# A change to a kernel

A Trainium2 kernel in raw Bass. Each change is traced through the code before it is run; then its result is given, and at the end why.

## The inputs

From the reference program:

~~~python
kernel_name = 'mk_decoder_preln_d1_seqx_r8_3d35d0'
~~~

The reference program's inputs, by name, type and shape:

~~~text
x: float32 [64, 128, 128]
ctx_1024: float32 [64, 120, 128]
mask_Bx1xS2x1_bk0: bool [64, 1, 120, 1]
L0_attn_W_DQ: float32 [128, 32]
L0_attn_W_UQ: float32 [32, 128]
L0_attn_W_QR: float32 [32, 64]
L0_attn_W_DKV: float32 [128, 32]
L0_attn_W_UK: float32 [32, 128]
L0_attn_W_UV: float32 [32, 128]
L0_attn_W_KR: float32 [128, 4]
L0_attn_W_O: float32 [128, 128]
L0_xattn_q1W: float32 [128, 128]
L0_xattn_w1W: float32 [128, 128]
L0_xattn_o1W: float32 [128, 128]
L0_xattn_q2W: float32 [128, 128]
L0_xattn_w2W: float32 [128, 128]
L0_xattn_o2W: float32 [128, 128]
L0_xattn_ffW1: float32 [128, 512]
L0_xattn_ffb1: float32 [512]
L0_xattn_ffW2: float32 [512, 128]
L0_xattn_ffb2: float32 [128]
L0_xattn_g1: float32 [128]
L0_xattn_b1: float32 [128]
L0_xattn_g2: float32 [128]
L0_xattn_b2: float32 [128]
L0_xattn_g3: float32 [128]
L0_xattn_b3: float32 [128]
L0_ffn_router_w: float32 [16, 128]
L0_ffn_router_b: float32 [16]
L0_ffn_expert_w: float32 [16, 128, 128]
~~~

## The kernel

This version passes the check below. Parts that the changes do not touch are left out, as marked.

~~~python
import math
from contextlib import ExitStack
import numpy as np
import concourse.bass as bass
from concourse import mybir
F32 = mybir.dt.float32
F16 = mybir.dt.float16
BF16 = mybir.dt.bfloat16
U8 = mybir.dt.uint8
ALU = mybir.AluOpType
ACT = mybir.ActivationFunctionType
AX = mybir.AxisListType.X
B, S, D = 64, 128, 128
SC = 120
H, DH, DR, DL = 16, 8, 4, 32
FF = 4 * D
E, TOPK = 16, 6
NJ, NG = 4, H // 4
NP = B // 2
QW = 4
NQ = B // QW
# ... lines 22 to 24 left out
MASKED = -2.0 ** 60
NO_LOGIT, TAKEN = -2.0 ** 126, -2.0 ** 127
SCALE_MLA = 1.0 / math.sqrt(DH + DR)
SCALE_X = float(np.float32(1.0 / math.sqrt(DH)))
P_LO = math.exp(-CLIP * SCALE_MLA)
MQ, MK, MV, MR = 0, H * DH, 2 * H * DH, 3 * H * DH
MEND = MR + H * DR + DR
# ... lines 32 to 34 left out
LEAD = 16
class Signal:
    def __init__(self, sem, base=0):
        self.sem, self.base = sem, LEAD + base
    def at(self, n):
        return self.base + n
def apart(eng):
    eng.nop(nofuse=True)
def decoder_kernel(nc, a, out):
    ctx = ExitStack()
    with ctx:
# ... lines 46 to 49 left out
        def sem(name):
            return ctx.enter_context(nc.semaphore(name))
        X = sb("X", [128, B, D])
        Y = sb("Y", [128, B, D])
# ... lines 54 to 58 left out
        cosT = sb("cosT", [128, DR])
        nsin = sb("nsin", [128, DR // 2])
        psin = sb("psin", [128, DR // 2])
        causal = sb("causal", [128, 128])
        sel32 = sb("sel32", [128, H])
# ... lines 64 to 67 left out
        nothing = sb("nothing", [128, 1])
# ... lines 69 to 72 left out
        w_mla = sb("w_mla", [128, MEND])
# ... lines 74 to 87 left out
        mask_b = sb("mask_b", [B, SC], U8)
        mask_f = sb("mask_f", [B, SC])
        maskbias = sb("maskbias", [SC, B])
# ... lines 91 to 98 left out
        xn = sb("xn", [128, 2, D])
# ... lines 100 to 105 left out
        V = sb("V", [128, 4, 16, 48])
# ... lines 107 to 111 left out
        O = sb("O", [128, 2, D])
# ... lines 113 to 124 left out
        SS = ps("SS", [128, NJ, NG, 128])
# ... lines 126 to 132 left out
        s_x = [sem(f"x_loaded{k}") for k in range(len(XB))]
        s_id, s_c, s_wd, s_w, s_w2, s_m = (sem(n) for n in
# ... lines 135 to 141 stand in the diff
        s_pad = sem("pair_buffers_padded")
        mn = ["stats", "aggr", "cent", "veps", "rstd", "xn", "xo_ps", "xo", "proj", "hi", "v", "lo", "t1", "rot",
              "rhi", "rlo", "kb", "qA_ps", "qA", "qB_ps", "qB", "k2_ps", "k2", "ST", "exp", "clip", "PV", "OT",
              "OTt", "rden", "O", "wo", "took"]
        mla = {n: Signal(sem(f"mla_{n}")) for n in mn}
        an = ["stats", "aggr", "veps", "rstd", "cent", "xn", "base", "xnT_ps", "xnT", "proj", "hi", "v", "lo",
              "qkA_ps", "qkA", "qkB_ps", "qkB", "S", "max", "mT_ps", "mT", "ST", "exp", "PV", "OT", "OTt",
              "rden", "O", "O_ps", "OTT", "wo", "took", "statsc", "aggrc", "vepsc", "rstdc", "centc", "nrm", "gain", "done"]
        pa = {n: Signal(sem(f"pair_{n}")) for n in an}
        pa.update({n: Signal(sem(f"pair_{n}"), -NP) for n in ("cxT_ps", "cxT", "nm")})
        s_ctx = [sem("ctx_loaded0"), sem("ctx_loaded1")]
# ... lines 153 to 159 stand in the diff
                if b == 0:
                    pe.wait_ge(m["qA"].sem, m["qA"].at(s + 1))
                    pe.wait_ge(m["qB"].sem, m["qB"].at(s + 1))
                    pe.wait_ge(m["k2"].sem, m["k2"].at(s + 1))
                pe.wait_ge(m["exp"].sem, m["exp"].at(4 * s + 2 * b))
# ... lines 165 to 171 left out
            def values(b):
                s = vals
                if b == 0:
                    pe.wait_ge(m["v"].sem, m["v"].at(s + 1))
                    pe.wait_ge(m["O"].sem, m["O"].at(s))
                else:
                    pe.wait_ge(m["OT"].sem, m["OT"].at(2 * s + 1))
                pe.wait_ge(m["clip"].sem, m["clip"].at(4 * s + 2 * b + 2))
                for g2 in range(2):
                    for i in range(2):
                        for c in range(4):
                            h = 8 * g2 + 2 * c + i
                            mm = pe.matmul(B2[32 * c:32 * c + 32, b * 256 + g2 * 128:b * 256 + (g2 + 1) * 128],
                                           V[:, s % 4, 8 * b + 4 * g2 + c, 16 * i:16 * i + 32],
                                           PP[s % 2][:, b, h % NJ, h // NJ, :], start=(i == 0), stop=(i == 1))
# ... lines 187 to 193 stand in the diff
                                      OT[:, c // 2, c % 2 * 128:(c % 2 + 1) * 128], id32[:])
                mm.then_inc(m["OTt"].sem, 1)
            if proj is not None:
                pe.wait_ge(m["took"].sem, m["took"].at(g - 2))
                pe.wait_ge(m["xn"].sem, m["xn"].at(proj + 1))
# ... lines 199 to 204 left out
            if split is not None:
                s = split
                pe.wait_ge(m["lo"].sem, m["lo"].at(s + 1))
                pe.wait_ge(m["rlo"].sem, m["rlo"].at(s + 1))
                for b in range(2):
                    for t in range(2):
                        for h in range(NG):
# ... lines 212 to 218 stand in the diff
                for b in range(2):
                    mm = pe.transpose(B3[:, 256 + b * 128:256 + (b + 1) * 128], O[:, b, :], id32[:])
                mm.then_inc(m["xo_ps"].sem, 1)
            if soft is not None:
                scores(1)
            if split is not None:
                s = split
                pe.wait_ge(m["kb"].sem, m["kb"].at(s + 1))
                pe.wait_ge(m["qA"].sem, m["qA"].at(s + 1))
                for b in range(2):
                    for h in range(NG):
# ... lines 230 to 236 stand in the diff
                for b in range(2):
                    mm = pe.matmul(B3[:, b * 128:(b + 1) * 128], OTT[:, b, :], w_o[:, 0, :], start=True, stop=True)
                mm.then_inc(m["wo"].sem, 1)
            if vals is not None:
                values(1)
# ... lines 242 to 248 stand in the diff
                pe.matmul(PB[:, 1, 0:MEND], xnT[:, 1, :], w_mla[:], start=True, stop=True)
                if split is not None:
# ... lines 251 to 257 stand in the diff
                act.wait_ge(m["ST"].sem, m["ST"].at(2 * s + b + 1))
                act.wait_ge(m["PV"].sem, m["PV"].at(2 * s - 2))
                for u in range(2):
                    act.activation(PP[s % 2][:, b, 2 * u:2 * u + 2].rearrange("k j g q -> k (j g q)"),
                                   SS[:, 2 * u:2 * u + 2].rearrange("k j g q -> k (j g q)"),
                                   ACT.Exp, scale=SCALE_MLA).then_inc(m["exp"].sem, 1)
            def take(b):
                s = vals
                act.wait_ge(m["PV"].sem, m["PV"].at(2 * s + b + 1))
                act.wait_ge(m["OTt"].sem, m["OTt"].at(s))
                act.activation(OT[:, b, :], B2[:, b * 256:(b + 1) * 256], ACT.Copy).then_inc(m["OT"].sem, 1)
            if split is not None:
# ... lines 270 to 276 left out
                act.wait_ge(m["PV"].sem, m["PV"].at(2 * s - 6))
# ... lines 278 to 294 left out
                act.wait_ge(m["proj"].sem, m["proj"].at(min(g + 2, NP)))
# ... lines 296 to 299 left out
            if split is not None:
                s = split
                act.wait_ge(m["k2_ps"].sem, m["k2_ps"].at(s + 1))
                act.activation(mQKT[:, s % 2, :, 2].rearrange("r b g k -> r b (g k)"),
                               B0h.rearrange("r b g k -> r b (g k)"), ACT.Copy).then_inc(m["k2"].sem, 1)
            if soft is not None:
# ... lines 306 to 312 stand in the diff
                z = PP[s % 2][:, i // 2, i % 2 * 2:i % 2 * 2 + 2].rearrange("k j g q -> k (j g) q")
                v.scalar_tensor_tensor(z, z, P_LO, causal[:].unsqueeze(1).broadcast_to([128, 2 * NG, 128]),
                                       ALU.max, ALU.min).then_inc(m["clip"].sem, 1)
            if split is not None:
                s = split
# ... lines 318 to 321 left out
                v.wait_ge(m["proj"].sem, m["proj"].at(s + 1))
# ... lines 323 to 325 left out
                v.tensor_tensor(y2[:, :, :, 1], xp[:, :, :, 0], sinw[:, 1], ALU.mult).then_inc(m["t1"].sem, 1)
            if norm is not None:
                s = norm
                if 2 * s in XB:
                    v.wait_ge(s_x[XB.index(2 * s)], 16)
                v.wait_ge(m["aggr"].sem, m["aggr"].at(s))
# ... lines 332 to 338 stand in the diff
                ot = B2[:].rearrange("t (h r) -> t h r", r=16)
# ... lines 340 to 342 left out
                v.tensor_tensor(O[:].rearrange("t b (h d) -> t (b h) d", d=DH), ot[:, :, 0:DH],
                                rden[:].unsqueeze(2).broadcast_to([128, 2 * H, DH]), ALU.mult
                                ).then_inc(m["O"].sem, 1)
            if norm is not None:
                s = norm
                v.wait_ge(m["stats"].sem, m["stats"].at(s + 1))
                v.wait_ge(m["xn"].sem, m["xn"].at(s))
# ... lines 350 to 366 left out
            if vals is not None:
                clip(vals, 3)
# ... lines 369 to 380 stand in the diff
                po.wait_ge(m["t1"].sem, m["t1"].at(s + 1))
                po.wait_ge(m["rlo"].sem, m["rlo"].at(s))
                po.tensor_tensor(rr, rt1, rt2, ALU.add).then_inc(m["rot"].sem, 1)
                po.wait_ge(m["rot"].sem, m["rot"].at(s + 1))
                po.wait_ge(m["k2_ps"].sem, m["k2_ps"].at(s))
                qr = rr[:, :, 0:H, :]
                kr = rr[:, :, H:H + 1, :].broadcast_to([128, 2, H, DR])
                d0, d1 = slice(DH, DQK), slice(DQK + DH, ROWS_MLA)
                po.tensor_copy(mQK[:, :, 0, :, d0], qr)
                po.tensor_copy(mQK[:, :, 1, :, d0], kr).then_inc(m["rhi"].sem, 1)
                po.wait_ge(m["rhi"].sem, m["rhi"].at(s + 1))
                po.tensor_tensor(mQK[:, :, 0, :, d1], qr, mQK[:, :, 0, :, d0], ALU.subtract)
                po.tensor_tensor(mQK[:, :, 1, :, d1], kr, mQK[:, :, 1, :, d0], ALU.subtract
                                 ).then_inc(m["rlo"].sem, 1)
                po.wait_ge(m["hi"].sem, m["hi"].at(s + 1))
                po.tensor_copy(mQK[:, :, 2, :, DQK:ROWS_MLA], mQK[:, :, 1, :, 0:DQK])
                po.wait_ge(m["lo"].sem, m["lo"].at(s + 1))
                po.wait_ge(m["rlo"].sem, m["rlo"].at(s + 1))
                po.tensor_copy(mQK[:, :, 2, :, 0:DQK], mQK[:, :, 1, :, DQK:ROWS_MLA]).then_inc(m["kb"].sem, 1)
            if norm is not None:
                s = norm
                po.wait_ge(m["aggr"].sem, m["aggr"].at(s + 1))
                po.wait_ge(m["xo_ps"].sem, m["xo_ps"].at(s))
                po.tensor_tensor(xn[:], X[:, 2 * s:2 * s + 2, :], mv[:, :, 0:1].broadcast_to([128, 2, D]),
                                 ALU.subtract).then_inc(m["cent"].sem, 1)
                po.wait_ge(m["rstd"].sem, m["rstd"].at(s))
                po.tensor_scalar(veps[:], mv[:, :, 1], LN_EPS, None, ALU.add).then_inc(m["veps"].sem, 1)
                po.wait_ge(m["veps"].sem, m["veps"].at(s + 1))
                po.tensor_tensor(rstd[:], veps[:], neghalf[:, 0:2], ALU.pow).then_inc(m["rstd"].sem, 1)
                po.wait_ge(m["cent"].sem, m["cent"].at(s + 1))
# ... lines 411 to 419 stand in the diff
            return SC if cross else S
        def pe_pair(pe, p4, cross, norm, proj, score, soft, vals, tran, outp, part):
            p = p4 % 2
            def slot(i):
                if score is not None:
# ... lines 425 to 431 left out
                    elif i == 2:
                        pe.wait_ge(pa["qkB"].sem, pa["qkB"].at(score + 1))
                if soft is not None:
                    bt, ut = ST_HALVES[i]
                    nkt = keys(cross(0))
                    pe.wait_ge(pa["exp"].sem, pa["exp"].at(4 * soft + i))
                    if i == 0:
                        pe.wait_ge(pa["mT"].sem, pa["mT"].at(soft + 1))
# ... lines 440 to 453 left out
                            mm.then_inc(pa["S"].sem, 1)
# ... lines 455 to 465 left out
            def values(b):
                s = vals
                nk = keys(cross(-1))
                if b == 0:
                    pe.wait_ge(pa["v"].sem, pa["v"].at(s + 1))
                    pe.wait_ge(pa["exp"].sem, pa["exp"].at(4 * s + 4))
                    pe.wait_ge(pa["O"].sem, pa["O"].at(s))
                else:
                    pe.wait_ge(pa["OT"].sem, pa["OT"].at(2 * s + 1))
                for g2 in range(2):
                    for i in range(2):
                        for c in range(4):
                            h = 8 * g2 + 2 * c + i
                            mm = pe.matmul(B2[32 * c:32 * c + 32, b * 256 + g2 * 128:b * 256 + (g2 + 1) * 128],
                                           V[0:nk, (p4 + 3) % 4, 8 * b + 4 * g2 + c, 16 * i:16 * i + 32],
                                           PP[1 - p][0:nk, b, h % NJ, h // NJ, :], start=(i == 0), stop=(i == 1))
                mm.then_inc(pa["PV"].sem, 1)
            def rows():
                if norm is not None:
                    s = norm
                    pe.wait_ge(pa["xn"].sem, pa["xn"].at(s + 1))
                    pe.wait_ge(pa["took"].sem, pa["took"].at(s - 5))
# ... lines 488 to 491 left out
            if part != 1:
# ... lines 493 to 499 left out
                if proj is not None:
                    s = proj
                    pe.wait_ge(pa["xnT"].sem, pa["xnT"].at(s + 1))
                    pe.wait_ge(pa["qkB"].sem, pa["qkB"].at(s))
# ... lines 504 to 513 left out
                    mm.then_inc(pa["proj"].sem, 1)
                if outp is not None:
                    s = outp
                    pe.wait_ge(pa["OTT"].sem, pa["OTT"].at(s + 1))
                    pe.wait_ge(pa["took"].sem, pa["took"].at(s))
# ... lines 519 to 523 left out
            if part != 0:
                if tran is not None:
                    s = tran
                    pe.wait_ge(pa["O"].sem, pa["O"].at(s + 1))
# ... lines 528 to 571 left out
                        pe.wait_ge(pa["took"].sem, pa["took"].at(outp + 1))
# ... lines 573 to 575 left out
        def act_pair(act, p4, cross, norm, proj, score, soft, vals, tran, outp, part):
# ... lines 577 to 582 left out
                    act.wait_ge(pa["PV"].sem, pa["PV"].at(2 * s - 2))
# ... lines 584 to 588 left out
                                   ).then_inc(pa["exp"].sem, 1)
                else:
                    act.activation(o, src, ACT.Exp, scale=SCALE_X).then_inc(pa["exp"].sem, 1)
            def take(b):
                s = vals
                act.wait_ge(pa["PV"].sem, pa["PV"].at(2 * s + b + 1))
# ... lines 595 to 600 left out
                    act.wait_ge(pa["proj"].sem, pa["proj"].at(s))
# ... lines 602 to 607 left out
                    act.wait_ge(pa["proj"].sem, pa["proj"].at(s + 1))
# ... lines 609 to 615 left out
                    act.wait_ge(pa["PV"].sem, pa["PV"].at(2 * s - 6))
# ... lines 617 to 621 left out
            if part != 0:
# ... lines 623 to 639 left out
                    act.wait_ge(pa["proj"].sem, pa["proj"].at(s))
# ... lines 641 to 651 left out
                if proj is not None:
# ... lines 653 to 655 left out
                    act.activation(QKT[:, p, 1].rearrange("r t g k -> r (t g k)"),
                                   B0h.rearrange("r t g k -> r (t g k)"), ACT.Copy).then_inc(pa["qkB"].sem, 1)
        def dve_pair(v, p4, cross, norm, proj, score, soft, vals, tran, outp, part):
# ... lines 659 to 662 left out
                v.wait_ge(pa["S"].sem, pa["S"].at(4 * s + i + 1))
# ... lines 664 to 667 left out
            if part != 1:
                if tran is not None:
                    s = tran
                    v.wait_ge(pa["OTt"].sem, pa["OTt"].at(s + 1))
                    v.wait_ge(pa["O"].sem, pa["O"].at(s))
# ... lines 673 to 676 left out
                    v.tensor_tensor(O[:].rearrange("t b (d h) -> t b h d", d=DH),
                                    ot[:, :, 0:DH].rearrange("t (b h) d -> t b h d", b=2),
                                    rden[:].rearrange("t (b h o) -> t b h o", b=2, o=1).broadcast_to([128, 2, H, DH]),
                                    ALU.mult).then_inc(pa["O"].sem, 1)
# ... lines 681 to 689 left out
                if outp is not None:
# ... lines 691 to 693 left out
                    v.wait_ge(pa["done"].sem, pa["done"].at(s - 1))
                    if not cross(-3):
                        v.wait_ge(pa["base"].sem, pa["base"].at(s + 1))
                    apart(v)
                    v.tensor_tensor(r0[:, 1 - p], B3[:, 0:256].rearrange("t (b d) -> t b d", b=2),
                                    Y[:, bass.ds(i0, 2), :], ALU.add).then_inc(pa["took"].sem, 1)
                if score is not None:
                    top(1)
                if norm is not None and not cross(3):
                    s = norm
                    v.wait_ge(pa["stats"].sem, pa["stats"].at(s + 1))
                    v.wait_ge(pa["xn"].sem, pa["xn"].at(s))
# ... lines 706 to 726 left out
            if part != 0:
                if outp is not None:
                    s = outp
                    v.wait_ge(pa["took"].sem, pa["took"].at(s + 1))
# ... lines 731 to 751 left out
        def pool_pair(po, p4, cross, norm, proj, score, soft, vals, tran, outp, part):
            p = p4 % 2
            def rsqrt(var, t, r, n, done, used, ve, rs):
                po.wait_ge(pa[done].sem, pa[done].at(n + 1))
# ... lines 756 to 761 left out
            if part != 1:
                if norm is not None and not cross(3):
# ... lines 764 to 766 left out
                    po.wait_ge(pa["base"].sem, pa["base"].at(s))
                    apart(po)
                    po.tensor_tensor(xn[:], X[:, bass.ds(2 * s, 2), :], mv[:, :, 0:1].broadcast_to([128, 2, D]),
                                     ALU.subtract).then_inc(pa["cent"].sem, 1)
                    rsqrt(mv[:, :, 1], veps, rstd, s, "aggr", "xn", "veps", "rstd")
                    po.wait_ge(pa["cent"].sem, pa["cent"].at(s + 1))
# ... lines 773 to 781 stand in the diff
                    po.wait_ge(pa["xnT_ps"].sem, pa["xnT_ps"].at(s))
                    apart(po)
                    po.tensor_copy(xn[:], Y[:, bass.ds(2 * (s - NP), 2), :]).then_inc(pa["xn"].sem, 1)
                if proj is not None and cross(2):
                    s = proj
                    po.wait_ge(pa["S"].sem, pa["S"].at(4 * s - 4))
# ... lines 788 to 793 stand in the diff
                    i0 = 2 * (s - NP) if cross(-3) else 2 * s
# ... lines 795 to 808 left out
                    po.tensor_tensor(Y[:, bass.ds(i0, 2), :], r, gb[:, 2 * k + 1:2 * k + 2, :].broadcast_to([128, 2, D]),
                                     ALU.add).then_inc(pa["done"].sem, 1)
        KINDS = ("norm", "proj", "score", "soft", "vals", "tran", "outp")
        AHEAD = (3, 2, 1, 0, -1, -2, -3)
        def pair_steps(eng, step, first, last, part=None, only=KINDS):
            for g in range(first, last):
                step(eng, g % 4, lambda d, g=g: g + d >= NP,
                     *(g + d if 0 <= g + d < 2 * NP and kind in only else None for kind, d in zip(KINDS, AHEAD)), part)
        def pair_loop(eng, step, cross):
            first = NP * cross + 4
# ... lines 819 to 840 left out
        NHC = FF // 128
        tT = QKT[:].rearrange("r a b t g k -> r (a b t g k)").bitcast(F32)[:, 0:2 * QW * 128].rearrange(
            "r (a n) -> r a n", a=2)
        def mlp_steps(eng, step, first, last):
            for s in range(first, last):
                step(eng, s, s % 2, lambda d, s=s: 0 <= s + d < NQ)
# ... lines 847 to 857 left out
        def mlp_pool_step(po, s, p, runs):
# ... lines 859 to 862 left out
            if runs(2):
                po.wait_ge(f["yT_ps"].sem, f["yT_ps"].at(s + 1))
                apart(po)
                po.tensor_copy(yb[:, p], Y[:, bass.ds(QW * (s + 2), QW), :]).then_inc(f["y"].sem, 1)
        def mlp_pe_step(pe, s, p, runs):
# ... lines 868 to 881 left out
            for c in range(NHC):
                if runs(0):
                    if c == 0:
                        pe.wait_ge(f["yT"].sem, f["yT"].at(s + 1))
                    pe.wait_ge(f["h"].sem, f["h"].at(NHC * s - NHC + c + 1))
# ... lines 887 to 904 left out
            if runs(0):
                pe.wait_ge(f["o"].sem, f["o"].at(s))
                for c in range(NHC):
                    pe.wait_ge(f["h"].sem, f["h"].at(NHC * s + c + 1))
                    mm = pe.matmul(B2[:], w_f2[:, c, :], hT[:, p, c, :], start=(c == 0), stop=(c == NHC - 1))
                mm.then_inc(f["o_ps"].sem, 1)
        def mlp_act_step(act, s, p, runs):
            q = 1 - p
            if runs(1):
                act.wait_ge(f["yT_ps"].sem, f["yT_ps"].at(s + 2))
                act.wait_ge(f["h_ps"].sem, f["h_ps"].at(NHC * s))
                act.activation(yT[:, q, :], B0[:], ACT.Copy).then_inc(f["yT"].sem, 1)
            for c in range(NHC):
                if runs(0):
                    act.wait_ge(f["h_ps"].sem, f["h_ps"].at(NHC * s + c + 1))
                    act.wait_ge(f["o_ps"].sem, f["o_ps"].at(s - 1))
# ... lines 921 to 929 left out
                act.wait_ge(f["o_ps"].sem, f["o_ps"].at(s + 1))
                act.wait_ge(f["b_ps"].sem, f["b_ps"].at(s - 1))
                act.activation(oT[:, p, :], B2[:], ACT.Identity, bias=b_f2[:, 0:1]).then_inc(f["o"].sem, 1)
        def mlp_dve_step(v, s, p, runs, beside=None):
# ... lines 934 to 1014 left out
        NGATE = 14
        def gate_stage(v, n, t):
# ... lines 1017 to 1050 left out
            elif n == 9:
                v.wait_ge(e["r"].sem, e["r"].at(t + 1))
                v.tensor_tensor(ga, S6, r, ALU.mult).then_inc(e["ga"].sem, 1)
# ... lines 1054 to 1060 left out
            elif n == 12:
                v.wait_ge(e["gr"].sem, e["gr"].at(t + 1))
                v.tensor_tensor(rr, r, gr, ALU.mult).then_inc(e["rr"].sem, 1)
            elif n == 13:
                v.wait_ge(e["rr"].sem, e["rr"].at(t + 1))
                v.wait_ge(e["sc"].sem, e["sc"].at(QW * (t - 2)))
                v.tensor_tensor(gate[:, t % 3], graw[:], bc(rr), ALU.mult).then_inc(e["gate"].sem, 1)
# ... lines 1068 to 1071 left out
        def moe_pe(pe, first, last):
            for n in range(first, last):
                m = n + 1
                if m < B:
                    if m % QW == 0:
                        pe.wait_ge(e["tb"].sem, e["tb"].at(m // QW + 1))
                    pe.wait_ge(e["sc"].sem, e["sc"].at(m - 1))
                    for c in (2, 3):
                        pe.matmul(bank(m % 2, c), tb[:, m // QW % 2, m % QW, :],
                                  w_e[:, 4 * c:4 * c + 4, :].rearrange("p e n -> p (e n)"),
                                  start=True, stop=True).then_inc(e["ya"].sem, 1)
                if n >= 0:
                    pe.wait_ge(e["acc"].sem, e["acc"].at(n - 1))
                    for c in (0, 1):
                        pe.matmul(bank(n % 2, c), tb[:, n // QW % 2, n % QW, :],
                                  w_e[:, 4 * c:4 * c + 4, :].rearrange("p e n -> p (e n)"),
                                  start=True, stop=True).then_inc(e["yd"].sem, 1)
# ... lines 1089 to 1091 left out
        def moe_act(act, first, last):
            for m in range(first, last):
                if m % QW == 2 and m // QW + 2 < NQ:
                    moe_exp(act, m // QW + 2)
                if m % QW == 0:
                    act.wait_ge(e["gate"].sem, e["gate"].at(m // QW + 1))
                act.wait_ge(e["p1"].sem, e["p1"].at(m - 1))
                for x in range(NA):
                    ex = E - NA + x
                    if x % 4 == 0:
                        act.wait_ge(e["ya"].sem, e["ya"].at(2 * m + 1 + x // 4))
                    ins = act.activation(sc[:, m % 2, x, :], bank(m % 2, ex // 4)[:, ex % 4 * D:(ex % 4 + 1) * D],
                                         ACT.Copy, scale=gate[:, m // QW % 3, m % QW, ex:ex + 1])
                ins.then_inc(e["sc"].sem, 1)
# ... lines 1106 to 1129 left out
        def gate_stages(v, t, first, last):
            for k in range(first, last):
                gate_stage(v, k, t)
# ... lines 1133 to 1154 left out
        def moe_store(sp):
            with sp.Fori(0, B // 2) as t:
                for b2 in range(2):
                    sp.wait_ge(e["out"].sem, e["out"].at(2 * t + b2 + 1))
                    sp.dma_start(out[bass.ds(2 * t + b2, 1)].rearrange("o t d -> (o t) d"),
                                 ob[:, b2, :]).then_inc(e_st[b2], 16)
            for b2 in range(2):
                sp.wait_ge(e_st[b2], 16 * (B // 2))
        @block.vector
        def _(v):
            v.memset(neghalf[:], -0.5).then_inc(s_vpad, 1)
# ... lines 1166 to 1170 left out
            latent_attention(v, dve_mla, -3, -2)
            v.wait_ge(s_id, 16)
            v.tensor_copy(id16[:], id32[:])
            v.wait_ge(s_wt, 1)
# ... lines 1175 to 1183 stand in the diff
            v.wait_ge(s_wf, 1)
# ... lines 1185 to 1252 stand in the diff
            latent_attention(pe, pe_mla, NP - 1, NP)
            pair_steps(pe, pe_pair, -2, -1, 1, ("proj",))
            latent_attention(pe, pe_mla, NP, NP + 1)
            pe.wait_ge(mla["took"].sem, mla["took"].at(NP - 1))
# ... lines 1257 to 1272 stand in the diff
            act.dma_start(w_dqkv[:, DL:2 * DL], a["L0_attn_W_DKV"]).then_inc(s_wd, 16)
            act.dma_start(w_uq[:, 0:H * DH], a["L0_attn_W_UQ"]).then_inc(s_w, 16)
# ... lines 1275 to 1354 stand in the diff
            sp.dma_start(w_o[:, 1, :], a["L0_xattn_o1W"]).then_inc(s_w2, 16)
            sp.dma_start(w_o[:, 2, :], a["L0_xattn_o2W"]).then_inc(s_w2, 16)
            sp.dma_start(w_f1[:], a["L0_xattn_ffW1"]).then_inc(s_w2, 16)
            sp.dma_start(w_f2[:], a["L0_xattn_ffW2"].rearrange("(c p) n -> p c n", p=128)).then_inc(s_w2, 16)
            sp.dma_start(b_f1[:], a["L0_xattn_ffb1"].rearrange("(c p) -> p c", p=128),
                         allow_slow_non_contiguous=True).then_inc(s_w2, 16)
            sp.dma_start(b_f2[:], a["L0_xattn_ffb2"].rearrange("(p o) -> p o", o=1)).then_inc(s_w2, 16)
            for k, name in enumerate(("g1", "b1", "g2", "b2", "g3", "b3")):
                sp.dma_start(gb[:, k, :], a["L0_xattn_" + name].partition_broadcast(128)).then_inc(s_w2, 16)
            sp.dma_start(b_r[:], a["L0_ffn_router_b"].partition_broadcast(128)).then_inc(s_w2, 16)
            sp.dma_start(w_e[:], a["L0_ffn_expert_w"].rearrange("e h n -> h e n")).then_inc(s_w2, 16)
            sp.dma_start(mask_rows[:], a["mask_Bx1xS2x1_bk0"].rearrange("b o s p -> (b o) (s p)")
                         .partition_broadcast(128)).then_inc(s_m, 16)
            sp.wait_ge(s_pad, 1)
            ctx_pair = lambda i: a["ctx_1024"][bass.ds(i, 2)].rearrange("b s d -> s b d")
            for p in range(2):
                sp.dma_start(cx[0:SC, p], ctx_pair(2 * p)).then_inc(s_ctx[p], 16)
            with sp.Fori(1, NP // 2) as t:
                for p in range(2):
                    sp.wait_ge(pa["cxT_ps"].sem, pa["cxT_ps"].at(NP + 2 * t + p - 1))
                    sp.dma_start(cx[0:SC, p], ctx_pair(4 * t + 2 * p)).then_inc(s_ctx[p], 16)
# ... lines 1376 to 1381 left out
def shape_constants():
# ... lines 1383 to 1386 left out
    part = np.arange(128)
# ... lines 1388 to 1408 left out
~~~

## The check

Each version is built for the chip and then run in the instruction-level simulator with its race detector on. The run must end, and the outputs must be finite and agree with the reference within bounds. A version can fail by a data race, a semaphore race, a deadlock, NaN or inf, wrong values, a read of memory that it has not written, or a refusal by the build. The simulator fills memory that was never written with NaN and refuses most reads of bytes that still belong to an earlier tile.

## Change 1, to the kernel above

~~~diff
--- before.py
+++ after.py
@@ -135,7 +135,8 @@
                                            ("identity_loaded", "consts_loaded", "wd_loaded", "mla_weights_loaded",
                                             "weights_loaded", "mask_loaded"))
         s_vzero, s_vpad, s_mask_f = sem("v_cleared"), sem("v_padded"), sem("mask_f_ready")
-        s_wo, s_small_in = sem("wo_loaded"), sem("mask_and_router_loaded")
+        s_wo, s_small_in = sem("wo_loaded"), sem("kr_mask_router_loaded")
+        s_late = sem("selector_and_causal_loaded")
         s_init, s_small = sem("init_done"), sem("small_transposed")
         s_wt, s_wtc, s_wf = (sem(n) for n in ("wd_transposed", "wd_copied", "wf_product"))
         s_prep2, s_prep = sem("later_weights_ready"), sem("weights_ready")
@@ -153,7 +154,7 @@
         NW2 = 4 + 2 + 4 + 6 + 2
         block = ctx.enter_context(nc.Block())
         ROPE = slice(MR, MEND)
-        def pe_mla(pe, g, norm, proj, split, soft, vals, outp):
+        def pe_mla(pe, g, norm, proj, split, soft, vals, outp, part=None):
             m = mla
             def scores(b):
                 s = soft
@@ -187,7 +188,7 @@
                 mm.then_inc(m["PV"].sem, 1)
             if soft is not None:
                 scores(0)
-            if outp is not None:
+            if outp is not None and part != 1:
                 pe.wait_ge(m["OT"].sem, m["OT"].at(2 * outp + 2))
                 for c in range(4):
                     mm = pe.transpose(B2[:, c * 128:(c + 1) * 128],
@@ -212,7 +213,7 @@
                             mm = pe.transpose((B0h, B1)[b][:, t, h, :],
                                               mQK[:, b, t, 4 * h:4 * h + 4, :].rearrange("t h r -> t (h r)"), id16[:])
                     mm.then_inc(m["qA_ps" if b == 0 else "qB_ps"].sem, 1)
-            if outp is not None:
+            if outp is not None and part != 0:
                 if proj is None:
                     pe.wait_ge(m["took"].sem, m["took"].at(g - 2))
                 pe.wait_ge(m["O"].sem, m["O"].at(outp + 1))
@@ -230,7 +231,7 @@
                         mm = pe.transpose(B0h[:, b, h, :],
                                           mQK[:, b, 2, 4 * h:4 * h + 4, :].rearrange("t h r -> t (h r)"), id16[:])
                 mm.then_inc(m["k2_ps"].sem, 1)
-            if outp is not None:
+            if outp is not None and part != 0:
                 pe.wait_ge(m["xo"].sem, m["xo"].at(g + 3))
                 if outp == 0:
                     pe.wait_ge(s_wo, 16)
@@ -242,7 +243,7 @@
             if proj is not None:
                 pe.wait_ge(m["xo"].sem, m["xo"].at(g + 3))
                 if proj == 0:
-                    pe.wait_ge(s_w, 16 * 5)
+                    pe.wait_ge(s_small_in, 48)
                     pe.wait_ge(s_prep, 1)
                 if split is not None:
                     pe.wait_ge(m["qB"].sem, m["qB"].at(split + 1))
@@ -251,7 +252,7 @@
                     pe.wait_ge(m["k2"].sem, m["k2"].at(split + 1))
                 pe.matmul(PB[:, 0, 0:MEND], xnT[:, 0, :], w_mla[:], start=True, stop=True
                           ).then_inc(m["proj"].sem, 1)
-        def act_mla(act, g, norm, proj, split, soft, vals, outp):
+        def act_mla(act, g, norm, proj, split, soft, vals, outp, part=None):
             m = mla
             def exps(b):
                 s = soft
@@ -306,7 +307,7 @@
                 exps(1)
             if vals is not None:
                 take(1)
-        def dve_mla(v, g, norm, proj, split, soft, vals, outp):
+        def dve_mla(v, g, norm, proj, split, soft, vals, outp, part=None):
             m = mla
             def clip(s, i):
                 v.wait_ge(m["exp"].sem, m["exp"].at(4 * s + i + 1))
@@ -332,7 +333,7 @@
                 for b in range(2):
                     ins = v.bn_stats(st6[:, b, :], X[:, 2 * s + b, :])
                 ins.then_inc(m["stats"].sem, 1)
-            if outp is not None:
+            if outp is not None and part != 1:
                 s = outp
                 v.wait_ge(m["OTt"].sem, m["OTt"].at(s + 1))
                 v.wait_ge(m["O"].sem, m["O"].at(s))
@@ -369,12 +370,12 @@
             if soft is not None:
                 clip(soft, 0)
                 clip(soft, 1)
-            if outp is not None:
+            if outp is not None and part != 0:
                 s = outp
                 v.wait_ge(m["wo"].sem, m["wo"].at(s + 1))
                 v.tensor_tensor(X[:, 2 * s:2 * s + 2, :], B3[:, 0:256].rearrange("t (b d) -> t b d", b=2),
                                 X[:, 2 * s:2 * s + 2, :], ALU.add).then_inc(m["took"].sem, 1)
-        def pool_mla(po, g, norm, proj, split, soft, vals, outp):
+        def pool_mla(po, g, norm, proj, split, soft, vals, outp, part=None):
             m = mla
             if split is not None:
                 s = split
@@ -411,9 +412,9 @@
                 po.wait_ge(m["rstd"].sem, m["rstd"].at(s + 1))
                 po.tensor_tensor(xn[:], xn[:], rstd[:].unsqueeze(2).broadcast_to([128, 2, D]), ALU.mult
                                  ).then_inc(m["xn"].sem, 1)
-        def latent_attention(eng, step, first, last):
+        def latent_attention(eng, step, first, last, part=None):
             for g in range(first, last):
-                step(eng, g, *(g + d if 0 <= g + d < NP else None for d in (3, 2, 1, 0, -1, -2)))
+                step(eng, g, *(g + d if 0 <= g + d < NP else None for d in (3, 2, 1, 0, -1, -2)), part)
         S_HALVES = ((0, 0), (0, 1), (1, 0), (1, 1))
         ST_HALVES = ((0, 1), (0, 0), (1, 1), (1, 0))
         def keys(cross):
@@ -773,9 +774,6 @@
                     po.wait_ge(pa["rstd"].sem, pa["rstd"].at(s + 1))
                     po.tensor_tensor(xn[:], xn[:], rstd[:].unsqueeze(2).broadcast_to([128, 2, D]), ALU.mult
                                      ).then_inc(pa["xn"].sem, 1)
-                    po.wait_ge(pa["xn"].sem, pa["xn"].at(s + 1))
-                    apart(po)
-                    po.tensor_copy(Y[:, bass.ds(2 * s, 2), :], xn[:]).then_inc(pa["base"].sem, 1)
                 if norm is not None and cross(3):
                     s = norm
                     po.wait_ge(pa["done"].sem, pa["done"].at(s - NP + 1))
@@ -788,6 +786,11 @@
                     apart(po)
                     po.tensor_copy(nmr[:, p], mask_rows[:, bass.ds(2 * (s - NP), 2), :]).then_inc(pa["nm"].sem, 1)
             if part != 0:
+                if norm is not None and not cross(3):
+                    s = norm
+                    po.wait_ge(pa["xn"].sem, pa["xn"].at(s + 1))
+                    apart(po)
+                    po.tensor_copy(Y[:, bass.ds(2 * s, 2), :], xn[:]).then_inc(pa["base"].sem, 1)
                 if outp is not None:
                     s = outp
                     k = 1 if cross(-3) else 0
@@ -1175,9 +1178,7 @@
             v.tensor_copy(w_dT[:, 0, :], B0[0:DL, 0:128])
             v.tensor_copy(w_dT[:, 1, :], B0[0:DL, 128:256]).then_inc(s_wtc, 1)
             v.tensor_copy(idb[:], id32[:])
-            v.wait_ge(s_small_in, 32)
-            v.tensor_copy(mask_f[:], mask_b[:]).then_inc(s_mask_f, 1)
-            v.wait_ge(s_c, 16 * 5)
+            v.wait_ge(s_c, 16 * 3)
             for k, sin in enumerate((nsin, psin)):
                 v.tensor_copy(sinw[:, k].rearrange("p b (h c) -> p (b h) c", c=DR // 2),
                               sin[:].unsqueeze(1).broadcast_to([128, 2 * (H + 1), DR // 2]))
@@ -1185,68 +1186,85 @@
             v.tensor_copy(w_mla[:, MQ:MK], B2[:, 0:128])
             v.tensor_copy(w_mla[:, MR:MR + H * DR], B2[:, 128:128 + H * DR])
             v.tensor_copy(w_mla[:, MK:MR], B1f[:, 0:256]).then_inc(s_prep, 1)
+            latent_attention(v, dve_mla, -2, -1)
+            v.wait_ge(s_small_in, 48)
+            v.tensor_copy(mask_f[:], mask_b[:]).then_inc(s_mask_f, 1)
+            v.wait_ge(s_late, 32)
             v.tensor_reduce(sel8[:, 0:NG], sel32[:].rearrange("p (g j) -> p g j", j=NJ), AX, ALU.add)
             v.tensor_reduce(sel8[:, NG:2 * NG], id32[:].rearrange("p (j r) -> p r j", j=NJ)[:, NG:2 * NG, :],
                             AX, ALU.add).then_inc(s_init, 1)
+            latent_attention(v, dve_mla, -1, 0)
             v.wait_ge(s_small, 1)
             v.tensor_copy(w_r[:], SS[:, 0, 1, 0:E])
-            v.tensor_scalar(maskbias[:], SS[0:SC, 0, 0, 0:B], MASKED * SCALE_X, None, ALU.mult)
+            v.tensor_scalar(maskbias[:], SS[0:SC, 0, 0, 0:B], MASKED * SCALE_X, None, ALU.mult
+                            ).then_inc(s_init, 1)
             v.wait_ge(s_init, 1)
             v.tensor_copy(sel[:], sel8[:].unsqueeze(2).broadcast_to([128, 2 * NG, 128])).then_inc(s_pad, 1)
-            latent_attention(v, dve_mla, -2, NP // 2)
+            latent_attention(v, dve_mla, 0, NP // 2)
             v.wait_ge(s_w2, 16 * NW2)
             for c, w in ((0, w_x1), (2, w_x2)):
                 ins = v.tensor_copy(w[:].rearrange("p a (h d) -> p a h d", d=DH),
                                     w_raw[:, c:c + 2, :].rearrange("p a (d h) -> p a h d", d=DH))
             ins.then_inc(s_prep2, 1)
-            latent_attention(v, dve_mla, NP // 2, NP - 2)
+            latent_attention(v, dve_mla, NP // 2, NP - 3)
             v.wait_ge(mla["aggr"].sem, mla["aggr"].at(NP))
             v.wait_ge(mla["xn"].sem, mla["xn"].at(NP))
             v.wait_ge(mla["took"].sem, mla["took"].at(4))
             pair_steps(v, dve_pair, -3, -2)
-            latent_attention(v, dve_mla, NP - 2, NP - 1)
+            latent_attention(v, dve_mla, NP - 3, NP - 1)
             pair_steps(v, dve_pair, -2, -1, 0, ("proj",))
             latent_attention(v, dve_mla, NP - 1, NP)
             pair_steps(v, dve_pair, -2, -1, None, ("norm",))
             pair_steps(v, dve_pair, -2, -1, 1, ("proj",))
             latent_attention(v, dve_mla, NP, NP + 1)
             pair_steps(v, dve_pair, -1, 0, 0)
-            latent_attention(v, dve_mla, NP + 1, NP + 2)
+            latent_attention(v, dve_mla, NP + 1, NP + 2, 0)
             pair_steps(v, dve_pair, -1, 0, 1)
+            pair_steps(v, dve_pair, 0, 1, 0)
+            latent_attention(v, dve_mla, NP + 1, NP + 2, 1)
             v.wait_ge(mla["took"].sem, mla["took"].at(NP))
-            pair_steps(v, dve_pair, 0, 4)
+            pair_steps(v, dve_pair, 0, 1, 1)
+            pair_steps(v, dve_pair, 1, 4)
             pair_loop(v, dve_pair, False)
             pair_steps(v, dve_pair, NP - 4, NP + 4)
             pair_loop(v, dve_pair, True)
             pair_steps(v, dve_pair, 2 * NP - 4, 2 * NP + 3)
+            v.wait_ge(pa["done"].sem, pa["done"].at(NP + 2))
+            mlp_steps(v, mlp_dve_step, 1, 2)
             v.wait_ge(pa["done"].sem, pa["done"].at(2 * NP))
-            mlp_steps(v, mlp_dve_step, -2, 4)
+            mlp_steps(v, mlp_dve_step, 2, 4)
             mlp_loop(v, mlp_dve_step)
-            mlp_steps(v, mlp_dve_step, 14, NQ + 3)
+            mlp_steps(v, mlp_dve_step, 14, NQ)
+            v.wait_ge(f["l"].sem, f["l"].at(2))
+            gate_stages(v, 0, 0, 4)
+            mlp_steps(v, mlp_dve_step, NQ, NQ + 1)
+            mlp_dve_step(v, NQ + 1, (NQ + 1) % 2, lambda d: d < -1, lambda: gate_stages(v, 0, 4, NGATE))
+            gate_stages(v, 1, 0, NGATE)
+            mlp_steps(v, mlp_dve_step, NQ + 2, NQ + 3)
             v.wait_ge(f["l"].sem, f["l"].at(NQ))
-            gate_stages(v, 0, 0, NGATE)
-            gate_stages(v, 1, 0, NGATE)
             moe_dve(v)
         @block.tensor
         def _(pe):
-            for z in pa.values():
-                pe.sem_inc(z.sem, LEAD)
             pe.wait_ge(s_id, 16)
             pe.wait_ge(s_wd, 16 * 2)
             pe.transpose(B0[0:DL, 0:128], w_dqkv[:, 0:DL], id32[:])
             pe.transpose(B0[0:DL, 128:256], w_dqkv[:, DL:2 * DL], id32[:]).then_inc(s_wt, 1)
             pe.wait_ge(s_wtc, 1)
-            pe.wait_ge(s_w, 16 * 5)
+            pe.wait_ge(s_w, 16 * 4)
             pe.matmul(B2[:, 0:192], w_dT[:, 0, :], w_uq[:], start=True, stop=True)
             pe.matmul(B1f[:, 0:256], w_dT[:, 1, :], w_ukv[:], start=True, stop=True).then_inc(s_wf, 1)
+            latent_attention(pe, pe_mla, -2, -1)
             pe.wait_ge(s_mask_f, 1)
             pe.transpose(SS[0:SC, 0, 0, 0:B], mask_f[:], id32[0:B, 0:B])
             pe.transpose(SS[:, 0, 1, 0:E], w_rt[:], id32[0:E, 0:E]).then_inc(s_small, 1)
-            latent_attention(pe, pe_mla, -2, NP - 1)
+            latent_attention(pe, pe_mla, -1, 0)
+            pe.wait_ge(s_init, 2)
+            latent_attention(pe, pe_mla, 0, NP - 2)
+            pe.wait_ge(mla["took"].sem, mla["took"].at(NP - 4))
+            pair_steps(pe, pe_pair, -3, -2)
+            latent_attention(pe, pe_mla, NP - 2, NP - 1)
             pe.wait_ge(mla["qB"].sem, mla["qB"].at(NP))
             pe.wait_ge(mla["k2"].sem, mla["k2"].at(NP))
-            pe.wait_ge(mla["took"].sem, mla["took"].at(NP - 3))
-            pair_steps(pe, pe_pair, -3, -2)
             pe.wait_ge(s_prep2, 1)
             pe.wait_ge(s_pad, 1)
             pair_steps(pe, pe_pair, -2, -1, 0, ("proj",))
@@ -1257,16 +1275,35 @@
             pair_steps(pe, pe_pair, -2, -1, None, ("norm",))
             pe.wait_ge(mla["exp"].sem, mla["exp"].at(4 * NP))
             pair_steps(pe, pe_pair, -1, 0, 0)
-            latent_attention(pe, pe_mla, NP + 1, NP + 2)
+            latent_attention(pe, pe_mla, NP + 1, NP + 2, 0)
+            pair_steps(pe, pe_pair, -1, 0, 1)
+            pair_steps(pe, pe_pair, 0, 1, 0)
+            latent_attention(pe, pe_mla, NP + 1, NP + 2, 1)
             pe.wait_ge(mla["took"].sem, mla["took"].at(NP))
-            pair_steps(pe, pe_pair, -1, 0, 1)
-            pair_steps(pe, pe_pair, 0, 2 * NP + 3)
-            pe.wait_ge(pa["done"].sem, pa["done"].at(2 * NP))
-            mlp_steps(pe, mlp_pe_step, -2, 4)
+            pair_steps(pe, pe_pair, 0, 1, 1)
+            pair_steps(pe, pe_pair, 1, 2 * NP - 1)
+            pair_steps(pe, pe_pair, 2 * NP - 1, 2 * NP, 0)
+            pe.wait_ge(pa["qkB"].sem, pa["qkB"].at(2 * NP))
+            mlp_steps(pe, mlp_pe_step, -1, 0)
+            pair_steps(pe, pe_pair, 2 * NP - 1, 2 * NP, 1)
+            pair_steps(pe, pe_pair, 2 * NP, 2 * NP + 1)
+            pair_steps(pe, pe_pair, 2 * NP + 1, 2 * NP + 2, 0)
+            pe.wait_ge(pa["exp"].sem, pa["exp"].at(8 * NP))
+            pe.wait_ge(pa["O"].sem, pa["O"].at(2 * NP))
+            mlp_steps(pe, mlp_pe_step, 0, 1)
+            pair_steps(pe, pe_pair, 2 * NP + 1, 2 * NP + 2, 1)
+            pair_steps(pe, pe_pair, 2 * NP + 2, 2 * NP + 3)
+            pe.wait_ge(pa["took"].sem, pa["took"].at(2 * NP))
+            mlp_steps(pe, mlp_pe_step, 1, 4)
             mlp_loop(pe, mlp_pe_step)
-            mlp_steps(pe, mlp_pe_step, 14, NQ + 3)
+            mlp_steps(pe, mlp_pe_step, 14, NQ + 1)
+            pe.wait_ge(f["h"].sem, f["h"].at(NHC * NQ))
+            pe.wait_ge(f["o"].sem, f["o"].at(NQ))
+            pe.wait_ge(f["r"].sem, f["r"].at(NQ))
+            moe_pe(pe, -1, 1)
+            mlp_steps(pe, mlp_pe_step, NQ + 1, NQ + 3)
             pe.wait_ge(f["l"].sem, f["l"].at(NQ))
-            moe_pe(pe, -1, B)
+            moe_pe(pe, 1, B)
         @block.scalar
         def _(act):
             act.dma_start(w_dqkv[:, 0:DL], a["L0_attn_W_DQ"]).then_inc(s_wd, 16)
@@ -1275,80 +1312,111 @@
             act.dma_start(w_uq[:, H * DH:], a["L0_attn_W_QR"]).then_inc(s_w, 16)
             act.dma_start(w_ukv[:, 0:H * DH], a["L0_attn_W_UK"]).then_inc(s_w, 16)
             act.dma_start(w_ukv[:, H * DH:], a["L0_attn_W_UV"]).then_inc(s_w, 16)
-            act.dma_start(w_mla[:, MEND - DR:MEND], a["L0_attn_W_KR"]).then_inc(s_w, 16)
+            act.dma_start(w_mla[:, MEND - DR:MEND], a["L0_attn_W_KR"]).then_inc(s_small_in, 16)
             act.dma_start(mask_b[:], a["mask_Bx1xS2x1_bk0"].rearrange("b o s p -> b (o s p)")).then_inc(s_small_in, 16)
             act.dma_start(w_rt[:], a["L0_ffn_router_w"]).then_inc(s_small_in, 16)
             act.dma_start(w_o[:, 0, :], a["L0_attn_W_O"]).then_inc(s_wo, 16)
             act.wait_ge(s_vpad, 1)
             act.activation(nothing[:], neghalf[:, 0:1], ACT.Exp)
             act.wait_ge(s_vpad, 2)
-            latent_attention(act, act_mla, -2, NP - 1)
+            latent_attention(act, act_mla, -2, 0)
+            act.wait_ge(s_vpad, 3)
+            latent_attention(act, act_mla, 0, NP - 2)
             act.wait_ge(mla["proj"].sem, mla["proj"].at(NP))
             pair_steps(act, act_pair, -3, -2)
+            latent_attention(act, act_mla, NP - 2, NP - 1)
             act.wait_ge(mla["PV"].sem, mla["PV"].at(2 * (NP - 2)))
             pair_steps(act, act_pair, -2, -1, 0, ("proj",))
             latent_attention(act, act_mla, NP - 1, NP)
             pair_steps(act, act_pair, -2, -1, 1, ("proj",))
             latent_attention(act, act_mla, NP, NP + 1)
             pair_steps(act, act_pair, -2, -1, None, ("norm",))
-            pair_steps(act, act_pair, -1, 0, 0)
+            pair_steps(act, act_pair, -1, 0)
+            pair_steps(act, act_pair, 0, 1, 0)
             latent_attention(act, act_mla, NP + 1, NP + 2)
-            pair_steps(act, act_pair, -1, 0, 1)
             act.wait_ge(mla["took"].sem, mla["took"].at(NP))
-            pair_steps(act, act_pair, 0, 4)
+            pair_steps(act, act_pair, 0, 1, 1)
+            pair_steps(act, act_pair, 1, 4)
             pair_loop(act, act_pair, False)
             pair_steps(act, act_pair, NP - 4, NP + 4)
             pair_loop(act, act_pair, True)
-            pair_steps(act, act_pair, 2 * NP - 4, 2 * NP + 3)
-            act.wait_ge(pa["done"].sem, pa["done"].at(2 * NP))
-            mlp_steps(act, mlp_act_step, -2, 4)
+            pair_steps(act, act_pair, 2 * NP - 4, 2 * NP - 1)
+            pair_steps(act, act_pair, 2 * NP - 1, 2 * NP, 0)
+            act.wait_ge(pa["PV"].sem, pa["PV"].at(2 * (2 * NP - 2)))
+            mlp_steps(act, mlp_act_step, -1, 0)
+            pair_steps(act, act_pair, 2 * NP - 1, 2 * NP, 1)
+            pair_steps(act, act_pair, 2 * NP, 2 * NP + 1)
+            mlp_steps(act, mlp_act_step, 0, 1)
+            pair_steps(act, act_pair, 2 * NP + 1, 2 * NP + 3)
+            mlp_steps(act, mlp_act_step, 1, 4)
             mlp_loop(act, mlp_act_step)
-            mlp_steps(act, mlp_act_step, 14, NQ + 3)
-            act.wait_ge(f["l"].sem, f["l"].at(NQ))
+            mlp_steps(act, mlp_act_step, 14, NQ)
             moe_exp(act, 0)
+            mlp_steps(act, mlp_act_step, NQ, NQ + 2)
+            moe_act(act, 0, 1)
+            mlp_steps(act, mlp_act_step, NQ + 2, NQ + 3)
             moe_exp(act, 1)
-            moe_act(act, 0, B)
+            moe_act(act, 1, B)
         @block.gpsimd
         def _(po):
             for z in mla.values():
                 po.sem_inc(z.sem, LEAD)
             po.wait_ge(s_vpad, 1)
-            latent_attention(po, pool_mla, -3, -2)
-            po.memset(V[:], 0.0).then_inc(s_vzero, 1)
-            po.wait_ge(s_vzero, 1)
-            po.memset(V[:, :, :, DH:DH + 1], 1.0)
-            po.memset(V[:, :, :, 32 + DH:32 + DH + 1], 1.0).then_inc(s_vpad, 1)
-            latent_attention(po, pool_mla, -2, NP - 1)
+            for first in (0, 2):
+                vp = V[:, first:first + 2]
+                po.memset(vp, 0.0).then_inc(s_vzero, 1)
+                po.wait_ge(s_vzero, first // 2 + 1)
+                po.memset(vp[:, :, :, DH:DH + 1], 1.0)
+                po.memset(vp[:, :, :, 32 + DH:32 + DH + 1], 1.0).then_inc(s_vpad, 1)
+                latent_attention(po, pool_mla, first // 2 - 3, first // 2 - 2)
+            latent_attention(po, pool_mla, -1, NP - 2)
             po.wait_ge(mla["xo_ps"].sem, mla["xo_ps"].at(NP))
+            pair_steps(po, pool_pair, -3, -2, 0)
+            latent_attention(po, pool_mla, NP - 2, NP - 1)
             po.wait_ge(mla["k2_ps"].sem, mla["k2_ps"].at(NP))
-            pair_steps(po, pool_pair, -3, 0)
+            pair_steps(po, pool_pair, -3, -2, 1)
+            pair_steps(po, pool_pair, -2, 0)
             po.wait_ge(mla["took"].sem, mla["took"].at(NP))
             po.wait_ge(s_m, 16)
             pair_steps(po, pool_pair, 0, 4)
             pair_loop(po, pool_pair, False)
             pair_steps(po, pool_pair, NP - 4, NP + 4)
             pair_loop(po, pool_pair, True)
-            pair_steps(po, pool_pair, 2 * NP - 4, 2 * NP + 3)
+            pair_steps(po, pool_pair, 2 * NP - 4, 2 * NP - 1)
+            po.wait_ge(pa["done"].sem, pa["done"].at(NP + 6))
+            po.wait_ge(pa["PV"].sem, pa["PV"].at(2 * (2 * NP - 3)))
+            mlp_steps(po, mlp_pool_step, -2, -1)
+            pair_steps(po, pool_pair, 2 * NP - 1, 2 * NP)
+            po.wait_ge(pa["PV"].sem, pa["PV"].at(2 * (2 * NP - 2)))
+            mlp_steps(po, mlp_pool_step, -1, 0)
+            pair_steps(po, pool_pair, 2 * NP, 2 * NP + 1)
+            mlp_steps(po, mlp_pool_step, 0, 1)
+            pair_steps(po, pool_pair, 2 * NP + 1, 2 * NP + 3)
             po.wait_ge(pa["done"].sem, pa["done"].at(2 * NP))
-            mlp_steps(po, mlp_pool_step, -2, 4)
+            mlp_steps(po, mlp_pool_step, 1, 4)
             mlp_loop(po, mlp_pool_step)
-            mlp_steps(po, mlp_pool_step, 14, NQ + 3)
-            po.wait_ge(f["l"].sem, f["l"].at(NQ))
+            mlp_steps(po, mlp_pool_step, 14, NQ)
+            po.wait_ge(f["o_ps"].sem, f["o_ps"].at(NQ))
+            po.wait_ge(f["t"].sem, f["t"].at(2))
             moe_rows(po, 0)
+            mlp_steps(po, mlp_pool_step, NQ, NQ + 1)
             moe_rows(po, 1)
+            mlp_steps(po, mlp_pool_step, NQ + 1, NQ + 3)
             moe_pool(po)
         @block.sync
         def _(sp):
             sp.dma_start(id32[:], a["c_ident"]).then_inc(s_id, 16)
             xv = a["x"].rearrange("b t d -> t b d")
             sp.dma_start(X[:, 0:XB[1], :], xv[:, 0:XB[1], :]).then_inc(s_x[0], 16)
-            for dst, name in ((nsin[:], "c_nsin"), (psin[:], "c_psin"), (sel32[:], "c_sel"), (cosT[:], "c_cos"),
-                              (causal[:], "c_causal")):
+            for dst, name in ((nsin[:], "c_nsin"), (psin[:], "c_psin"), (cosT[:], "c_cos")):
                 sp.dma_start(dst, a[name]).then_inc(s_c, 16)
             for k, b0 in list(enumerate(XB))[1:]:
+                if k == 2:
+                    sp.dma_start(sel32[:], a["c_sel"]).then_inc(s_late, 16)
+                    sp.dma_start(causal[:], a["c_causal"]).then_inc(s_late, 16)
                 b1 = (*XB, B)[k + 1]
                 sp.dma_start(X[:, b0:b1, :], xv[:, b0:b1, :]).then_inc(s_x[k], 16)
-            for z in (*f.values(), *e.values()):
+            for z in (*pa.values(), *f.values(), *e.values()):
                 sp.sem_inc(z.sem, LEAD)
             for k, name in enumerate(("q1W", "w1W", "q2W", "w2W")):
                 sp.dma_start(w_raw[:, k, :], a["L0_xattn_" + name]).then_inc(s_w2, 16)
~~~

### Trace

1. Hunks in order.
- `s_small_in` now counts KR, mask and router (48). `s_w` drops to 64. New `s_late` covers sel32 and causal, and `s_c` drops to 48.
- The mla steps gain `part`: `part` 0 keeps OTt (B2) and O; 1 keeps O to B3, `wo` and `took`.
- Pool: the `base` copy into Y moves to `part != 0`.
- DVE prologue: small work is spread between mla steps -2, -1 and 0, and `s_init` gets a second increment.
- PE prologue: LEAD for `pa` moves to sync, mask/router transposes (SS) follow step -2, and `s_init` 2 is awaited.
- Pair step -3 moves earlier on all engines; pair 0 part 0 precedes mla `took` 32.
- MLP steps interleave with the last pair steps, and gate/MoE starts with the last MLP steps.
- ACT and Pool: V is padded in two halves (`s_vpad` 2 and 3).

2. Load semaphores. `s_w` has W_UQ, QR, UK and UV: 4 × 16 = 64, as waited. `s_small_in` has three DMAs, 48, and both PE (`proj == 0`) and DVE wait for the full total. KR lands in `w_mla[:, MEND - DR:MEND]`, first read by proj 0 after `wait_ge(s_small_in, 48)`. `s_c` has nsin, psin and cosT: 48. No wait takes a partial total, which matters because the Trainium skill's DMA page says only the full count means that all data landed.

3. Are `sel32` and `causal` there before their readers? `v.wait_ge(s_late, 32)` precedes the `tensor_reduce` of sel32; causal is read in `clip`, first at mla step 0. They are issued at `k == 2`, so XB needs three entries; XB's line is left out.

4. LEAD for `pa`. Sync adds 16 after load starts that wait for nothing. A wait `at(n)` is 16+n, or n-16 for the three shifted signals used from NP on. Could real increments alone meet it? Early pair waits such as `base.at(0)` = 16 hold Pool until LEAD arrives. The same sync loop already serves `f` and `e`, and it sits ahead of sync's `s_pad` wait, so nothing blocks it.

5. V halves. Pool zeroes slots 0-1 (`s_vzero` 1), writes ones, and `s_vpad` reaches 2. It runs step -3, then slots 2-3 reach 3, then step -2. ACT steps -2 and -1 write at most slot 0 (split 0). `s_vpad` 3 comes before step 0 (split 1). DVE supplies count 1 and Pool waits for it first, so the increments are ordered.

6. Prologue cycle? PE step -2 needs xn(1), xo(1), `s_prep` and 48; DVE gives `s_prep` first. DVE step -2 needs only xn(1) from Pool step -3. Then mask_f releases PE's SS transposes, which give `s_small`. DVE step -1 needs proj(1), issued in PE step -2. PE step -1 needs DVE's t1 and Pool's rlo. All advance.

7. SS bank 0: DVE reads it for `w_r` and `maskbias`, and PE scores overwrite it at step 0. The maskbias instruction increments `s_init` to 2, and PE waits for 2 before step 0. The `w_r` read is earlier on the same FIFO engine. DVE's own `s_init` 1 is reached by the sel8 write, and the second increment follows it in order. This closes.

8. Pair -3, with NP = 32. DVE finishes mla step 28, whose norm is s=31, so aggr(32) is issued. xn(32) is Pool step 28. Pool runs to step 29 and awaits xo_ps(32), which is PE step 29. PE awaits took(28), which is DVE step 29 (outp 27), after DVE's pair -3. DVE's pair -3 needs no PE work. No cycle.

9. B3 around PE pair -3. took(28) frees the DVE read, and xo(32) was waited for in PE step 29. ACT then copies the pair's xnT before its mla step 30. Could PE's O transposes into B3 at step 30 meet that copy? PE first runs split 31 with `m["lo"].at(32)`. The lines producing hi and lo are left out, but ACT holds the PV(2s-6) guard in its split part. If hi comes from ACT step 30, the wait orders the copy. Whether ACT's xo copy at step 30 touches the xnT half (lines 296 to 299) is also unseen.

10. `base` split. `base` for s=0 now follows `k2_ps` 32 in pair -3 part 1. Pair -2 waits `base.at(1)` before overwriting xn, so xn is preserved. In full steps the copy keeps its `xn.at(s+1)` wait.

11. Step 33 split. Its outp is 31 and all other kinds are None, so the parts cannot duplicate work. PE: OTt into B2; pair -1 part 1; pair 0 part 0; then O into B3. Pair 0's proj 2 waits xnT(3), so ACT has finished with pair 2's rows. The earlier `took.at(NP - 1)` clears B3 before pair -1 part 1, and took(32) comes before pair 0 part 1.

12. Pool's pair 0 waits took(32). Does anything in pair 0 part 0 need its xn(4)? DVE norm 3 waits `xn.at(3)`, from Pool pair -1. PE `rows()` would need xn(4); its call is left out. It writes behind `took.at(s-5)`, which for s=g+3 equals `took.at(outp + 1)`, a wait printed late in `part != 0`. That points to part 1, so no cycle is shown.

13. PP and V at pair 0: ACT's exp into PP[0] waits for ST, which PE issues after mla values(31). V slot 2 was last read by mla s=30, earlier still on PE.

14. MLP entry. Pool's steps -2, -1 and 0 copy Y rows 0-11, that is cross pairs 0-5; `done.at(NP + 6)` covers them. Step 1 waits for 2*NP. PE step -1 writes B0 after qkB(64). Step 0 follows exp(256) for SS and O(64) for B2. O(64) comes from DVE pair 65 part 0, needing OT(128) from ACT pair 64, before ACT's MLP 0. OTT(63) for outp 62 should come from ACT's tran in pair 64; that line is hidden.

15. DVE MLP step 1 after done(34) uses rows 0-3. Skipping steps -2 to 0 drops nothing if DVE's first stage is `runs(-1)`; PE's `o_ps` at `runs(0)` suggests so. Buffer aliases with Pool's last pairs are left out.

16. Tail. PE waits h(64), o(16) and r(16), then `moe_pe(-1, 1)` fills banks (0,0..3), (1,2) and (1,3), leaving (1,0) and (1,1) for MLP 17-18. `lambda d: d < -1` at step 17 agrees with `0 <= 17 + d < 16` for stages -2 and -3. ACT's moe_exp(1) follows MLP 18 while DVE's gate 1 precedes DVE MLP 18; a cycle would need PE or ACT step 18 to depend on DVE step 18, and no printed line shows that. moe_act(0,1) needs gate(1), finished in DVE's step 17, and ya from PE.

17. Weighing. No printed line breaks. The riskiest new access is the reuse of SS bank 0 by PE scores after the small transposes, closed by `pe.wait_ge(s_init, 2)`. What risk is left lies in hidden lines: the xo copy, `rows()`, aliases at MLP entry and the tail banks. The forecast is a pass.

Verdict before the run: it passes the check (chance of passing: 75 in 100).

### Result

The version passed the check. It also gave the right result on a Trainium2 chip.

## Why change 1 passed

A near version failed with a data race:

~~~text
PsumBankConflict: PSUM bank conflict (core 0): PE WRITE(SS) and the earlier DVE READ(SS) both use PSUM bank 0, partitions 0-31, and nothing orders them: the earlier instruction is DVE instruction #37 and engine PE is only synchronized with DVE instructions through #35.
Prior Instruction I-111 : DVE TensorScalarPtr out=[dt.float32@maskbias_set:[[64, 120], [1, 64]]] in=[dt.float32@SS_set:[[2048, 120], [1, 64]], -407619300065542140] op0=AluOpType.mult reverse0=False op1=AluOpType.bypass reverse1=False apply_transpose=False is_tensor_scalar_addr=False is_scalar_tensor_tensor=False is_tensor_tensor_scan=False negate_second_output=False 
[cut]
~~~

From that version to this one:

~~~diff
--- before.py
+++ after.py
@@ -1197,5 +1197,6 @@
             v.wait_ge(s_small, 1)
             v.tensor_copy(w_r[:], SS[:, 0, 1, 0:E])
-            v.tensor_scalar(maskbias[:], SS[0:SC, 0, 0, 0:B], MASKED * SCALE_X, None, ALU.mult)
+            v.tensor_scalar(maskbias[:], SS[0:SC, 0, 0, 0:B], MASKED * SCALE_X, None, ALU.mult
+                            ).then_inc(s_init, 1)
             v.wait_ge(s_init, 1)
             v.tensor_copy(sel[:], sel8[:].unsqueeze(2).broadcast_to([128, 2 * NG, 128])).then_inc(s_pad, 1)
@@ -1257,5 +1258,7 @@
             pe.transpose(SS[0:SC, 0, 0, 0:B], mask_f[:], id32[0:B, 0:B])
             pe.transpose(SS[:, 0, 1, 0:E], w_rt[:], id32[0:E, 0:E]).then_inc(s_small, 1)
-            latent_attention(pe, pe_mla, -1, NP - 2)
+            latent_attention(pe, pe_mla, -1, 0)
+            pe.wait_ge(s_init, 2)
+            latent_attention(pe, pe_mla, 0, NP - 2)
             pe.wait_ge(mla["took"].sem, mla["took"].at(NP - 4))
             pair_steps(pe, pe_pair, -3, -2)
~~~

The change splits the DVE prologue. `latent_attention(v, dve_mla, -1, 0)` now runs before the two reads of SS, `w_r` and `maskbias`. PE's first `scores(0)` at step 0 writes SS again, bank 0 included, where the small transposes lie.

In the starting kernel both reads came before every DVE mla step from -2 on. Step 0's waits on `qA`, `qB` and `k2` at 1 go back through Pool's `rlo` and `rot` to DVE's `t1` of step -1, so they covered the reads. After the move that `t1` comes before the reads, and the chain no longer reaches them.

The near version shows the gap. Its message names PE WRITE(SS) against the DVE read that fills `maskbias`, DVE instruction #37, with PE synchronized only through #35.

This version adds `.then_inc(s_init, 1)` to that instruction and `pe.wait_ge(s_init, 2)` before step 0. The first count comes from the sel8 reduction earlier on DVE, so 2 implies that the `maskbias` read is done; the `w_r` read stands before it in the DVE's FIFO.

The deciding rule comes from the message and from the Trainium skill's PSUM page: two engines' accesses to one bank and quadrant must be ordered.

The trace in hindsight. The forecast was right. Step 7 decided it: it pairs the DVE reads in SS bank 0 with PE's step-0 scores and closes them with count 2 of `s_init`. It does not say why the old chain through `t1` had ceased to cover the reads.



Steps 9, 12, 13, 14, 15 and 16 rested partly on left-out lines: the xo copy, the place of the `rows()` call, the V slot that the pair steps write, ACT's OTT copy, the first stage and buffer aliases at MLP entry, and the last MLP steps. The pass settles for the simulator that none of these fails the check, and the chip run gave the right result; neither shows which hidden line protects each place.

To carry over. When an engine's step is moved ahead of its reads of a PSUM bank, check whether another engine's next write there was ordered only through that step's signals, and look for a count that the last read itself increments.
